# A change to a kernel

A Trainium2 kernel in raw Bass. Each change is traced through the code before it is run; then its result is given, and at the end why.

## The inputs

From the reference program:

~~~python
kernel_name = 'mk_seq_preln_d2_jaxref_r8_2b0eb3'
~~~

The reference program's inputs, by name, type and shape:

~~~text
L0_attn_x: float32 [4, 1024, 128]
L0_attn_ln1_g: float32 [128]
L0_attn_ln1_b: float32 [128]
L0_attn_Wq: float32 [128, 1024]
L0_attn_bq: float32 [1024]
L0_attn_Wk: float32 [128, 1024]
L0_attn_bk: float32 [1024]
L0_attn_Wv: float32 [128, 1024]
L0_attn_bv: float32 [1024]
L0_attn_Wg: float32 [128, 1024]
L0_attn_bg: float32 [1024]
L0_attn_decay_logit: float32 [16]
L0_attn_Wo: float32 [1024, 128]
L0_attn_bo: float32 [128]
L0_attn_ln2_g: float32 [128]
L0_attn_ln2_b: float32 [128]
L0_attn_W1: float32 [128, 512]
L0_attn_b1: float32 [512]
L0_attn_W2: float32 [512, 128]
L0_attn_b2: float32 [128]
L0_ffn_Wg: float32 [128, 16]
L0_ffn_bg: float32 [16]
L0_ffn_bias: float32 [16]
L0_ffn_W1: float32 [16, 128, 256]
L0_ffn_b1: float32 [16, 256]
L0_ffn_W2: float32 [16, 256, 128]
L0_ffn_b2: float32 [16, 128]
L1_attn_Wq: float32 [128, 128]
L1_attn_bq: float32 [128]
L1_attn_Wk: float32 [128, 128]
L1_attn_bk: float32 [128]
L1_attn_Wv: float32 [128, 128]
L1_attn_bv: float32 [128]
L1_attn_Wo: float32 [128, 128]
L1_attn_bo: float32 [128]
L1_ffn_Wq: float32 [128, 128]
L1_ffn_bq: float32 [128]
L1_ffn_Wk: float32 [128, 128]
L1_ffn_bk: float32 [128]
L1_ffn_Wv: float32 [128, 128]
L1_ffn_bv: float32 [128]
L1_ffn_Wo: float32 [128, 128]
L1_ffn_bo: float32 [128]
L1_ffn_Wg: float32 [128, 8]
L1_ffn_bg: float32 [8]
L1_ffn_W1: float32 [8, 128, 512]
L1_ffn_b1: float32 [8, 512]
L1_ffn_W2: float32 [8, 512, 128]
L1_ffn_b2: float32 [8, 128]
L1_ffn_g1: float32 [128]
L1_ffn_be1: float32 [128]
L1_ffn_g2: float32 [128]
L1_ffn_be2: float32 [128]
~~~

## The kernel

This version passes the check below. Parts that the changes do not touch are left out, as marked.

~~~python
import numpy as np
import concourse.bass as bass
from concourse import mybir
from contextlib import ExitStack, contextmanager
F32 = mybir.dt.float32
F32R = mybir.dt.float32r
U32 = mybir.dt.uint32
ALU = mybir.AluOpType
ACT = mybir.ActivationFunctionType
AX = mybir.AxisListType
B, L, D = 4, 1024, 128
P = 128
NT = L // P
HALF = 512
NH = L // HALF
TPH = HALF // P
CH = 16 * 64 // P
FF = 512 // P
HEADS, DH = 16, 8
GH = 4
NG = HEADS // GH
GR = GH * DH
VE = DH + 1
VW = 32
ROWS_QK = 3 * DH + 1
PART_STORES = 6
KT = 64
KM = KT // GR
EPS = 1e-5
# ... lines 30 to 36 left out
NCOLS = at
ROWS = {name: i for i, name in enumerate(("bo", "b2", "att0_bv", "att0_bo", "att1_bv", "att1_bo",
                                          "g1", "be1", "g2", "be2"))}
GATES = {name: i for i, name in enumerate(("moe0_bg", "moe0_bias", "moe1_bg"))}
FIRST_LOADS = 12
INV = 8
PLACES = 8
SLOT_TILES = 80
# ... lines 45 to 49 left out
NCONSTS = at
@contextmanager
def stage(nc, *names):
    with ExitStack() as ctx:
        sems = [ctx.enter_context(nc.semaphore(n)) for n in names]
        with nc.Block() as block:
            yield (block, *sems)
        numbers = sorted(s.num for s in sems)
        first = 0
        for n in range(1, len(numbers) + 1):
            if n == len(numbers) or numbers[n] != numbers[n - 1] + 1:
                nc.gpsimd.sem_clear(range(numbers[first], numbers[n - 1] + 1))
                first = n
        nc.all_engine_barrier()
def chain(eng, sem):
    done = [0]
    def link(ins):
        done[0] += 1
        ins.then_inc(sem, 1)
        eng.wait_ge(sem, done[0])
    return link
NORM = ("step", "var_ready", "std_ready", "tile_ready", "turned", "y_copied")
def norm_vector(dve, t, sems, src, dst, twice=None, row_gain=None, row_shift=None):
# ... lines 73 to 77 left out
        last = dve.bn_stats(t["stats"][:, i, :], src[:, i, :])
    link(last)
    for i in range(NT):
        last = dve.bn_aggr(t["mv"][:, i, :], t["stats"][:, i, :])
    link(last)
    last = dve.tensor_scalar(t["var"][:, 0, :], t["mv"][:, :, 1], EPS, None, ALU.add)
    if twice is not None:
        last = dve.tensor_scalar(t["var"][:, 1, :], t["mv"][:, :, 1], 1 + EPS, EPS * EPS, ALU.mult, ALU.add)
# ... lines 86 to 92 left out
    for way, to in ((1, twice), (0, dst)):
        if to is None:
            continue
        for i in range(NT):
            last = dve.tensor_scalar(to[:, i, :], src[:, i, :], t["mv"][:, i, 0:1], t["rstd"][:, way, i:i + 1],
                                     ALU.subtract, ALU.mult)
            if row_gain is None and way == ways - 1:
                last.then_inc(tile_ready, 1)
    if row_gain is not None:
# ... lines 102 to 104 left out
def norm_scalar_root(act, t, sems, ways=1):
    act.wait_ge(sems[1], 1)
    act.activation(t["std"][:, 0:ways, :], t["var"][:, 0:ways, :], ACT.Sqrt).then_inc(sems[2], 1)
def norm_scalar_copy(act, t, sems, dst_t, gain=None, shift=None, bank0=0):
    turned, y_copied = sems[4:6]
    for h in range(NH):
        act.wait_ge(turned, TPH * (h + 1))
        out, bank = dst_t[:, h * HALF:(h + 1) * HALF], t["psum"][:, bank0 + h, :]
        if gain is None:
            act.activation(out, bank, ACT.Copy).then_inc(y_copied, 1)
        else:
            act.activation(out, bank, ACT.Identity, scale=gain, bias=shift).then_inc(y_copied, 1)
def norm_tensor(pe, t, sems, dst, bank0=0):
    for i in range(NT):
        pe.wait_ge(sems[3], i + 1)
        pe.transpose(t["psum"][:, bank0 + i // TPH, (i % TPH) * P:(i % TPH + 1) * P], dst[:, i, :],
                     t["ident"][:, :]).then_inc(sems[4], 1)
def split_inputs(act, t, sems, high):
    for h in range(NH):
        act.wait_ge(sems[5], h + 1)
        s = slice(h * HALF, (h + 1) * HALF)
        act.activation(t["y_high"][:, s], t["y_f"][:, s], ACT.Copy).then_inc(high, 1)
def take_low_inputs(dve, t, high):
    for h in range(NH):
        dve.wait_ge(high, h + 1)
        s = slice(h * HALF, (h + 1) * HALF)
        dve.tensor_tensor(t["y_low"][:, s], t["y_f"][:, s], t["y_high"][:, s].bitcast(F32), ALU.subtract)
def recurrence_start(nc, t, w):
    with stage(nc, *NORM, "high", "w_high") as (block, *sems, high, w_high):
        @block.sync
        def _(sp):
            sp.wait_ge(t["first_loaded"], 16 * (FIRST_LOADS - 4))
        @block.vector
        def _(dve):
            norm_vector(dve, t, sems, t["x"](), t["xn"], twice=t["yn"])
            for i in range(4):
                dve.wait_ge(w_high, i + 1)
                dve.tensor_tensor(w.low[:, i, :], t["ffh"][:, i, :], w.high[:, i, :].bitcast(F32),
                                  ALU.subtract)
            take_low_inputs(dve, t, high)
        @block.scalar
        def _(act):
            norm_scalar_root(act, t, sems, 2)
            act.wait_ge(t["weights_loaded"], 16 * 4)
            for i in range(4):
                act.activation(w.high[:, i, :], t["ffh"][:, i, :], ACT.Copy).then_inc(w_high, 1)
            norm_scalar_copy(act, t, sems, t["y_f"], t["col"]("ln1_g"), t["col"]("ln1_b"))
            split_inputs(act, t, sems, high)
        @block.tensor
        def _(pe):
            norm_tensor(pe, t, sems, t["yn"])
def recurrence(nc, t, w):
    units = [(c, h) for c in range(CH) for h in range(NH)]
    NB, LAG, BANKS = 3, 2, 6
    psum, col = t["psum"], t["col"]
    with stage(nc, *NORM, "proj_done", "act_used", "dve_used", "scanned", "gated", "out_done", "x_added", "x_summed") as \
            (block, *sems, proj_done, act_used, dve_used, scanned, gated, out_done, x_added, x_summed):
        @block.tensor
        def _(pe):
            def project(u):
                c, h = units[u]
                for i, m in enumerate((2, 1, 3, 0)):
                    n = 4 * u + i
                    if n >= BANKS:
                        u0, i0 = divmod(n - BANKS, 4)
                        pe.wait_ge(dve_used if i0 % 2 else act_used, 2 * u0 + i0 // 2 + 1)
                    for k, (a, y) in enumerate(((w.high, "y_high"), (w.high, "y_low"), (w.low, "y_high"))):
                        last = pe.matmul(psum[:, n % BANKS, :], a[:, m, c * P:(c + 1) * P],
                                         t[y][:, h * HALF:(h + 1) * HALF], start=(k == 0), stop=(k == 2))
                    last.then_inc(proj_done, 1)
            def output(u):
                c, h = units[u]
                pe.wait_ge(gated, u + 1)
                for i in range(TPH):
                    last = pe.matmul(psum[:, BANKS + h, i * P:(i + 1) * P], t["gated"][:, u % NB, i * P:(i + 1) * P],
                                     w.o[:, c, :], start=(c == 0 and i == 0), stop=(c == CH - 1),
                                     skip_group_check=True)
                last.then_inc(out_done, 1)
            for u in range(len(units) + LAG):
# ... lines 184 to 204 left out
        def _(dve):
            for u, (c, h) in enumerate(units):
# ... lines 207 to 213 left out
                if h:
                    dve.wait_ge(scanned, u)
                start = t["state"][:, (u - 1) % 2, HALF - 1:HALF] if h else 0.0
                dve.tensor_tensor_scan(t["state"][:, u % 2, :], t["decay"][:, c:c + 1].to_broadcast([P, HALF]),
                                       t["kv"][:, u % 2, :], start, ALU.mult, ALU.add).then_inc(scanned, 1)
                dve.wait_ge(proj_done, 4 * u + 4)
# ... lines 220 to 223 left out
            for h in range(NH):
                dve.wait_ge(out_done, len(units) - NH + h + 1)
                s = slice(h * TPH, (h + 1) * TPH)
                dve.scalar_tensor_tensor(t["x2"][:, s, :], psum[:, BANKS + h, :].rearrange("p (a d) -> p a d", d=D),
                                         64 ** -0.5, t["x2"][:, s, :], ALU.mult, ALU.add).then_inc(x_summed, 1)
# ... lines 229 to 231 left out
        def _(pool):
            pool.tensor_tensor(t["x2"][:, :, :], t["xn"][:, :, :], t["row"]("bo"), ALU.add).then_inc(x_added, 1)
            for u in range(len(units)):
                pool.wait_ge(scanned, u + 1)
                pool.wait_ge(dve_used, 2 * u + 2)
                if u >= NB:
                    pool.wait_ge(out_done, u - NB + 1)
                pool.tensor_tensor(t["gated"][:, u % NB, :], t["state"][:, u % 2, :], t["qg"][:, u % 2, :],
                                   ALU.mult).then_inc(gated, 1)
def feed_forward(nc, t, w):
    psum, col = t["psum"], t["col"]
    with stage(nc, *NORM, "high", "hidden", "gelued", "out_done", "x_step") as \
            (block, *sems, high, hidden, gelued, out_done, x_step):
        @block.tensor
        def _(pe):
            for n in range(FF * NH):
                f, h = n // NH, n % NH
                if n >= 4:
                    pe.wait_ge(gelued, n - 3)
                pe.matmul(psum[:, n % 4, :], w.w1[:, f * P:(f + 1) * P], t["y_t"][:, h * HALF:(h + 1) * HALF],
                          start=True, stop=True).then_inc(hidden, 1)
            norm_tensor(pe, t, sems, t["yn"], 4)
            pe.wait_ge(gelued, FF * NH)
# ... lines 255 to 261 left out
        def _(act):
            norm_scalar_root(act, t, sems, 2)
            for n in range(FF * NH):
                f, h = n // NH, n % NH
                act.wait_ge(hidden, n + 1)
                act.activation(t["ffh"][:, f, h * HALF:(h + 1) * HALF], psum[:, n % 4, :], ACT.Gelu,
                               bias=col("b1", f)).then_inc(gelued, 1)
            norm_scalar_copy(act, t, sems, t["y_f"], t["col"]("ln1_g"), t["col"]("ln1_b"), 4)
            split_inputs(act, t, sems, high)
        @block.gpsimd
        def _(pool):
            link = chain(pool, x_step)
            link(pool.tensor_tensor(t["x"](), t["x"](), t["x2"][:, :, :], ALU.add))
            link(pool.tensor_tensor(t["x"](), t["x"](), t["row"]("b2"), ALU.add))
        @block.vector
        def _(dve):
            norm_vector(dve, t, sems, t["x_next"](), t["xn"], twice=t["yn"])
            take_low_inputs(dve, t, high)
            dve.wait_ge(x_step, 2)
            for h in range(NH):
                dve.wait_ge(out_done, TPH * (h + 1))
                s = slice(h * TPH, (h + 1) * TPH)
                dve.tensor_tensor(t["x"](h * TPH, TPH), psum[:, 6 + h, :].rearrange("p (a d) -> p a d", d=D),
                                  t["x"](h * TPH, TPH), ALU.add)
def pick_two(dve, link, t, layer, E, to_exp, exped):
    lg, mx, ix, sel, wt, tmp = (t[k] for k in ("lg", "mx8", "ix8", "sel", "wt", "tmp2"))
    L3 = [P, B * NT, E]
    if layer:
        link(dve.tensor_reduce(tmp[:, :, 0], lg[:, :, :], AX.X, ALU.max))
        dve.tensor_tensor(lg[:, :, :], lg[:, :, :], tmp[:, :, 0:1].to_broadcast(L3), ALU.subtract).then_inc(to_exp, 1)
        dve.wait_ge(exped, 1)
        link(dve.tensor_reduce(tmp[:, :, 0], lg[:, :, :], AX.X, ALU.add))
        link(dve.reciprocal(tmp[:, :, 1], tmp[:, :, 0]))
        link(dve.tensor_tensor(lg[:, :, :], lg[:, :, :], tmp[:, :, 1:2].to_broadcast(L3), ALU.mult))
    for i in range(B * NT):
        last = dve.max(mx[:, i, :], lg[:, i, :])
    link(last)
    for i in range(B * NT):
        last = dve.max_index(ix[:, i, :], mx[:, i, :], lg[:, i, :])
# ... lines 301 to 306 left out
    else:
        dve.tensor_tensor(tmp[:, :, 0], mx[:, :, 1], mx[:, :, 0], ALU.subtract).then_inc(to_exp, 1)
        dve.wait_ge(exped, 1)
        link(dve.tensor_scalar(tmp[:, :, 0], tmp[:, :, 1], 1.0, None, ALU.add))
        link(dve.reciprocal(wt[:, :, 0], tmp[:, :, 0]))
        link(dve.tensor_tensor(wt[:, :, 1], tmp[:, :, 1], wt[:, :, 0], ALU.mult))
def route(nc, t, layer, E, tiles):
    psum, T, TE = t["psum"], B * NT, B * NT * E
# ... lines 315 to 317 left out
    iota = t["iota"]
    with stage(nc, "step", "to_exp", "exped", "both_ready", "counted") as \
            (block, step, to_exp, exped, both_ready, counted):
        @block.scalar
        def _(act):
            act.wait_ge(to_exp, 1)
            if layer:
                act.activation(lg[:, :, :], lg[:, :, :], ACT.Exp).then_inc(exped, 1)
            else:
                act.activation(t["tmp2"][:, :, 1], t["tmp2"][:, :, 0], ACT.Exp).then_inc(exped, 1)
        @block.tensor
        def _(pe):
            pe.wait_ge(both_ready, 1)
            both_flat = both[:, :, :].rearrange("p t e -> p (t e)")
            pe.matmul(psum[:, 0, 0:TE], t["before"][:, :], both_flat, start=True, stop=True)
            pe.matmul(psum[:, 1, 0:TE], t["ones"][:, :], both_flat, start=True, stop=True).then_inc(counted, 1)
        @block.vector
        def _(dve):
            link = chain(dve, step)
            pick_two(dve, link, t, layer, E, to_exp, exped)
            experts_row = iota[:, 0:E].unsqueeze(1).to_broadcast(L3)
            dve.tensor_tensor(oh0[:, :, :], experts_row, sel[:, :, 0:1].to_broadcast(L3), ALU.is_equal)
# ... lines 340 to 366 left out
def floor(dve, link, x, lowest):
    link(dve.tensor_scalar(x, x, -lowest, None, ALU.add))
    link(dve.tensor_scalar(x, x, float(3 * 2 ** 22), None, ALU.add))
    link(dve.tensor_scalar(x, x, -float(3 * 2 ** 22), None, ALU.add))
def invert(nc, t, tiles):
    psum, T = t["psum"], B * NT
# ... lines 373 to 396 left out
        def _(pe):
            for n in range(pairs):
                if n % G == 0:
                    pe.wait_ge(lo_ready, n // G + 1)
                pe.wait_ge(hi_ready, n + 1)
                last = pe.matmul(psum[:, 2, 0:tiles], t["lo_hot"][:, (n // G) % 2, n % G, :],
                                 t["hi_hot"][:, n % (2 * G), 0:tiles], start=(n == 0), stop=(n == pairs - 1))
                last.then_inc(used, 1)
def expert_tiles(nc, t, tiles, F, func):
    psum, W1, W2, B1 = t["psum"], 0, F * P, 2 * F * P
    B2 = B1 + F
    NX, NST = PLACES, 3
    with stage(nc, "staged", "turned", "x_ready", "hidden", "activated", "y_done", "y_ready",
# ... lines 410 to 415 left out
        def _(pool):
            for i in range(tiles):
                if i >= NX:
                    pool.wait_ge(turned, i - NX + 1)
                pool.indirect_dma_start(t["x_in"][:, i % NX, :], None, t["n_rows"],
                                        bass.IndirectOffsetOnAxis(ap=t["token_of"][:, i:i + 1], axis=0))\
                    .then_inc(gathered[i % NX], 16)
        @block.sync
        def _(sp):
            for i in range(tiles):
                sp.wait_ge(y_ready, i + 1)
                sp.dma_start(t["answers"][i * P:(i + 1) * P, :], t["y_out"][:, i % NX, :]).then_inc(stored[i % NX], 16)
            for i in range(tiles - NX, tiles):
                sp.wait_ge(stored[i % NX], 16 * (i // NX + 1))
        @block.tensor
        def _(pe):
            def turn(i):
                pe.wait_ge(gathered[i % NX], gathers[i % NX] + 16 * (i // NX + 1))
                if i >= 2:
                    pe.wait_ge(x_ready, i - 1)
                pe.transpose(psum[:, i % 2, 0:P], t["x_in"][:, i % NX, :], t["ident"][:, :]).then_inc(turned, 1)
            def up(i):
                pe.wait_ge(x_ready, i + 1)
                pe.wait_ge(staged, i + 1)
                if i >= 2:
                    pe.wait_ge(activated, F * (i - 1))
                for f in range(F):
                    last = pe.matmul(psum[:, 2 + i % 2, f * P:(f + 1) * P],
                                     t["stage"][:, i % NST, W1 + f * P:W1 + (f + 1) * P], t["x_t"][:, i % 2, :],
                                     start=True, stop=True)
                last.then_inc(hidden, 1)
            def down(i):
                pe.wait_ge(activated, F * (i + 1))
                if i >= 2:
                    pe.wait_ge(y_ready, i - 1)
                for f in range(F):
                    last = pe.matmul(psum[:, 4 + i % 2, 0:P], t["hid"][:, i % 2, f, :],
                                     t["stage"][:, i % NST, W2 + f * P:W2 + (f + 1) * P],
                                     start=(f == 0), stop=(f == F - 1))
                last.then_inc(y_done, 1)
# ... lines 456 to 463 left out
        def _(act):
            for i in range(tiles):
                act.wait_ge(hidden, i + 1)
                if i >= 2:
                    act.wait_ge(y_done, i - 1)
                for f in range(F):
                    act.activation(t["hid"][:, i % 2, f, :], psum[:, 2 + i % 2, f * P:(f + 1) * P], func,
                                   bias=t["stage"][:, i % NST, B1 + f:B1 + f + 1]).then_inc(activated, 1)
        @block.vector
        def _(dve):
            def x_copy(i):
                dve.wait_ge(turned, i + 1)
                if i >= 2:
                    dve.wait_ge(hidden, i - 1)
                dve.tensor_copy(t["x_t"][:, i % 2, :], psum[:, i % 2, 0:P]).then_inc(x_ready, 1)
            def y_copy(i):
                dve.wait_ge(y_done, i + 1)
                if i >= NX:
                    dve.wait_ge(stored[i % NX], 16 * (i // NX))
                dve.tensor_tensor(t["y_out"][:, i % NX, :], psum[:, 4 + i % 2, 0:P],
                                  t["stage"][:, i % NST, B2:B2 + P], ALU.add).then_inc(y_ready, 1)
            def stage_weights(i):
                e = dve.value_load(t["expert_of"][0:1, i:i + 1], min_val=0, max_val=t["E"] - 1)
                if i >= NST:
                    dve.wait_ge(y_ready, i - NST + 1)
                dve.tensor_copy(t["stage"][:, i % NST, :], t["ew"][:, bass.ds(e, 1), :]
                                .rearrange("p a c -> p (a c)")).then_inc(staged, 1)
# ... lines 491 to 498 left out
def fetch(pool, t, b):
    for i in range(NT):
        for k in range(2):
            pool.indirect_dma_start(t["back"][:, b % 2, i, k, :], None, t["answers"],
                                    bass.IndirectOffsetOnAxis(ap=t["slot_of"][:, b * NT + i, k:k + 1], axis=0))\
                .then_inc(t["fetched"], 16)
            t["fetches"] += 16
def combine(dve, t, b, copied, mixed, out, base):
    dve.tensor_copy(t["w_now"][:, :, :], t["wt"][:, bass.ds(b * NT, NT), :]).then_inc(copied, 1)
    dve.wait_ge(copied, 1)
    for i in range(NT):
        dve.scalar_tensor_tensor(t["mixed"][:, i, :], t["back"][:, b % 2, i, 0, :], t["w_now"][:, i, 0:1],
                                 base(i, 1).rearrange("p a d -> p (a d)"), ALU.mult, ALU.add).then_inc(mixed, 1)
    for i in range(NT):
        dve.wait_ge(mixed, i + 1)
        dve.scalar_tensor_tensor(out(i, 1).rearrange("p a d -> p (a d)"), t["back"][:, b % 2, i, 1, :],
                                 t["w_now"][:, i, 1:2], t["mixed"][:, i, :], ALU.mult, ALU.add).then_inc(mixed, 1)
    dve.wait_ge(mixed, 2 * NT)
def gate_logits(nc, t, w, layer, b, E, src, row_gain=None, row_shift=None):
    with stage(nc, *NORM, "done", "logit_step", "stored") as (block, *sems, done, logit_step, stored):
        @block.sync
        def _(sp):
            sp.wait_ge(sems[3], NT)
            sp.dma_start(t["n_rows"][bass.ds(b * L, L), :].rearrange("(i p) d -> p i d", p=P),
                         t["xn"][:, :, :]).then_inc(stored, 16)
            sp.wait_ge(stored, 16)
        if layer == 1:
            @block.gpsimd
            def _(pool):
                pool.wait_ge(sems[3], NT)
                pool.tensor_copy(t["n_view"](), t["xn"][:, :, :])
        @block.scalar
        def _(act):
            norm_scalar_root(act, t, sems)
            norm_scalar_copy(act, t, sems, t["y_t"])
        @block.tensor
        def _(pe):
            norm_tensor(pe, t, sems, t["xn"])
            for i in range(NT):
                pe.wait_ge(sems[5], i // TPH + 1)
                last = pe.matmul(t["psum"][:, 2, i * E:(i + 1) * E], t["y_t"][:, i * P:(i + 1) * P],
                                 w.gate[layer][:, 0:E], start=True, stop=True)
            last.then_inc(done, 1)
        @block.vector
        def _(dve):
            norm_vector(dve, t, sems, src, t["xn"], row_gain=row_gain, row_shift=row_shift)
            v = t["lg"][:, bass.ds(b * NT, NT), :]
            dve.wait_ge(done, 1)
            dve.tensor_tensor(v, t["psum"][:, 2, 0:NT * E].rearrange("p (t e) -> p t e", e=E),
                              t["grow"](f"moe{layer}_bg", E), ALU.add).then_inc(logit_step, 1)
            if layer == 0:
                dve.wait_ge(logit_step, 1)
                dve.tensor_tensor(v, v, t["grow"]("moe0_bias", E), ALU.add)
def finish(nc, t, b):
    xn, x2, x = t["xn"], t["x2"], t["x"]
    with stage(nc, *NORM, "copied", "mixed", "added") as (block, *sems, copied, mixed, added):
        @block.sync
        def _(sp):
            for h in range(NH):
                sp.wait_ge(added, h + 1)
                sp.dma_start(t["out_v"][b, :, h * TPH:(h + 1) * TPH, :], x(h * TPH, TPH))\
                    .then_inc(t["out_stored"], 16)
        @block.gpsimd
        def _(pool):
            if b + 1 < B:
                fetch(pool, t, b + 1)
                pool.wait_ge(t["fetched"], t["fetches"])
        @block.scalar
        def _(act):
            norm_scalar_root(act, t, sems)
        @block.vector
        def _(dve):
            combine(dve, t, b, copied, mixed, lambda i, n: xn[:, i:i + n, :], t["n_view"])
            norm_vector(dve, t, sems, xn, x2, row_gain=t["row"]("g2"), row_shift=t["row"]("be2"))
            dve.wait_ge(sems[3], NT)
            for h in range(NH):
                dve.tensor_tensor(x(h * TPH, TPH), x(h * TPH, TPH), x2[:, h * TPH:(h + 1) * TPH, :],
                                  ALU.add).then_inc(added, 1)
def attention_inputs(nc, t, w, layer, a, b):
    psum, col = t["psum"], t["col"]
    wq, wk, wqr, wkr, wv, wo = w.att[layer]
    jobs = [(k, h) for k in range(2) for h in range(NH)]
    with stage(nc, *NORM, "proj_done", "rot_used", "summed", "high", "low", "v_done", "rot_a", "copied", "mixed") as \
            (block, *sems, proj_done, rot_used, summed, high, low, v_done, rot_a, copied, mixed):
        stored, before = t["parts_stored"], PART_STORES * 16 * (B * layer + b)
        @block.sync
        def _(sp):
            for k, (first, second, third) in enumerate((("qh", "qh", "ql"), ("kh", "kl", "kh"))):
                for i, part in enumerate((first, second, third)):
                    sp.wait_ge(low if part in ("ql", "kl") else high, NH * (k + 1))
                    sp.dma_start(t["parts"][b, k, :, i * DH:(i + 1) * DH, :],
                                 a[part][:, :].bitcast(F32)).then_inc(stored, 16)
        @block.tensor
        def _(pe):
            norm_tensor(pe, t, sems, t["xn"], 6)
            for n, (k, h) in enumerate(jobs):
                if n >= 2:
                    pe.wait_ge(rot_used, n - 1)
                pe.wait_ge(sems[5], h + 1)
                for i, m in enumerate(((wq, wqr), (wk, wkr))[k]):
                    pe.matmul(psum[:, 2 * (n % 2) + i, :], m, t["y_t"][:, h * HALF:(h + 1) * HALF],
                              start=True, stop=True).then_inc(proj_done, 1)
            for i in range(NT):
                last = pe.matmul(psum[:, 4 + i // TPH, (i % TPH) * P:(i % TPH + 1) * P], t["y_t"][:, i * P:(i + 1) * P],
                                 wv, start=True, stop=True)
                if i % TPH == TPH - 1:
                    last.then_inc(v_done, 1)
        @block.vector
        def _(dve):
            if layer == 0:
                combine(dve, t, b, copied, mixed, t["x"], t["x"])
            norm_vector(dve, t, sems, t["x"](), t["xn"])
            for n, (k, h) in enumerate(jobs):
                s = slice(h * HALF, (h + 1) * HALF)
                name = "qk"[k]
                dve.wait_ge(proj_done, 2 * n + 1)
                if n >= 2:
                    dve.wait_ge(summed, n - 1)
                    dve.wait_ge(low, n - 1)
                dve.scalar_tensor_tensor(a["ra"][:, n % 2, :], psum[:, 2 * (n % 2), :], col(f"att{layer}_b{name}"),
                                         t["cos"][:, s], ALU.add, ALU.mult).then_inc(rot_a, 1)
                dve.wait_ge(proj_done, 2 * n + 2)
                dve.scalar_tensor_tensor(a["rb"][:, n % 2, :], psum[:, 2 * (n % 2) + 1, :],
                                         col(f"att{layer}_b{name}r"), t["sin"][:, s],
                                         ALU.add, ALU.mult).then_inc(rot_used, 1)
                dve.wait_ge(rot_a, n + 1)
                dve.wait_ge(rot_used, n + 1)
                dve.tensor_tensor(a["rot"][:, n % 2, :], a["ra"][:, n % 2, :], a["rb"][:, n % 2, :],
                                  ALU.add).then_inc(summed, 1)
            for h in range(NH):
                dve.wait_ge(v_done, h + 1)
                bias = t["rows"][:, ROWS[f"att{layer}_bv"]:ROWS[f"att{layer}_bv"] + 1, :].to_broadcast([P, TPH, D])
                dve.tensor_tensor(t["v_ext"][:, b * NT + h * TPH:b * NT + (h + 1) * TPH, 0:HEADS * VE]
                                  .rearrange("p i (h c) -> p i h c", c=VE)[:, :, :, 0:DH],
                                  psum[:, 4 + h, :].rearrange("p (i h d) -> p i h d", i=TPH, d=DH),
                                  bias.rearrange("p i (h d) -> p i h d", d=DH), ALU.add)
        @block.gpsimd
        def _(pool):
            def take_low(n):
                k, h = jobs[n]
                s = slice(h * HALF, (h + 1) * HALF)
                hi, lo = ((a["qh"], a["ql"]), (a["kh"], a["kl"]))[k]
                pool.wait_ge(high, n + 1)
                if before:
                    pool.wait_ge(stored, before)
                pool.tensor_tensor(lo[:, s], a["rot"][:, n % 2, :], hi[:, s].bitcast(F32),
                                  ALU.subtract).then_inc(low, 1)
            if layer == 0 and b + 1 < B:
                fetch(pool, t, b + 1)
            if b == B - 1:
                pool.memset(a["qs"][:, :, :].bitcast(F32), 0.0)
                pool.memset(a["ks"][:, :, :, :].bitcast(F32), 0.0)
            pool.wait_ge(sems[3], NT)
            pool.tensor_tensor(t["sum"](), (t["x"]() if layer == 0 else t["xn"][:, :, :]),
                               t["row"](f"att{layer}_bo"), ALU.add)
            for n in range(len(jobs)):
                take_low(n)
            if layer == 0 and b + 1 < B:
                pool.wait_ge(t["fetched"], t["fetches"])
        @block.scalar
        def _(act):
            norm_scalar_root(act, t, sems)
            norm_scalar_copy(act, t, sems, t["y_t"], bank0=6)
            for n, (k, h) in enumerate(jobs):
                s = slice(h * HALF, (h + 1) * HALF)
                act.wait_ge(summed, n + 1)
                if before:
                    act.wait_ge(stored, before)
                act.activation((a["qh"], a["kh"])[k][:, s], a["rot"][:, n % 2, :], ACT.Copy).then_inc(high, 1)
UN = GH * NT
NKF = 4
NP = 3 * GH
S_BANK, NS = 0, 3
M_BANK, NM = 3, 4
O_BANK = 7
STEPS = NH * NT
LEAD = 24
UH = UN // NH
WARM = 8
GROUPS = B * NG
def fill_plan():
    plan = [[] for _ in range(GROUPS * STEPS + 8)]
    first = [("max", *divmod(u, UN), k) for u in range(LEAD) for k in range(2)]
    first.insert(2 * UH + 4, ("turn_max", 0, 0, 0))
    for u in range(LEAD, GROUPS * UN):
        s = (u - LEAD) // 2
        plan[s] += [("max", *divmod(u, UN), k) for k in range(2)]
    for g in range(GROUPS):
        for h in range(NH):
            if g or h:
                plan[STEPS * g + NT * h - 3].append(("turn_max", g, h, 0))
        for h in range(NH):
            plan[STEPS * g + NT * (h + 1) + 1].append(("turn_out", g, h, 0))
        if g % NG == NG - 1:
            s = STEPS * (g + 1)
            plan[s + 3] += [("turn_o", g // NG, h, 0) for h in range(NH)]
            plan[s + 5] += [("project", g // NG, h, 0) for h in range(NH)]
    return first, plan
def attention(nc, t, w, layer, a):
    psum = t["psum"]
    first, plan = fill_plan()
    fills = first + [f for at in plan for f in at]
    number = {f: n for n, f in enumerate(fills)}
    by_act = [f[0] == "turn_o" for f in fills]
    nsteps = GROUPS * STEPS
    heads = ((2, 0), (3, 1))
    units = [j for _ in range(NT) for step in range(2) for j in heads[step]]
    def place(u):
        return u // GH, units[u]
    with stage(nc, "loaded0", "loaded1", "loaded2", "loaded3", "row0", "row1", "filled", "used", "turned",
               "merged", "scored", "exped", "weighed", "out_copied", "recip", "o_copied") as \
            (block, loaded0, loaded1, loaded2, loaded3, row0, row1, filled, used, turned,
             merged, scored, exped, weighed, out_copied, recip, o_copied):
        loaded, row = (loaded0, loaded1, loaded2, loaded3), (row0, row1)
        @block.sync
        def _(sp):
            def load(g):
                if g >= NKF:
                    sp.wait_ge(scored, GH * STEPS * (g - NKF + 1))
                b, h0, n = g // NG, (g % NG) * GH, g % NKF
                if b == B - 1:
                    sp.wait_ge(t["parts_stored"], PART_STORES * 16 * B * (layer + 1))
                for j in range(GH):
                    r = slice(GR * j, GR * j + ROWS_QK)
                    sp.dma_start(a["qs"][r, n, :].bitcast(F32), t["parts"][b, 0, h0 + j, :, :]).then_inc(loaded[n], 16)
                    sp.dma_start(a["ks"][r, n, j % KM, :].bitcast(F32), t["parts"][b, 1, h0 + j, :, :])\
                        .then_inc(loaded[n], 16)
            def store_maxima(g, h):
                sp.wait_ge(turned, NH * g + h + 1)
                r = ROWS_QK - 1
                sp.dma_start(a["qs"][r:P:GR, g % NKF, h * HALF:(h + 1) * HALF].bitcast(F32)
                             .rearrange("r (i c) -> r i c", c=P), a["m_row"][:, h, :].bitcast(F32)).then_inc(row[h], 16)
            for g in range(3):
                load(g)
            for g in range(GROUPS):
                for h in range(NH):
                    store_maxima(g, h)
                if g + 3 < GROUPS:
                    load(g + 3)
        @block.tensor
        def _(pe):
            made = [0]
            def ring(n):
                if n >= NM:
                    m = n - NM
                    if by_act[m]:
                        pe.wait_ge(o_copied, sum(by_act[:m + 1]))
                    else:
                        pe.wait_ge(used, m + 1 - sum(by_act[:m + 1]))
                return M_BANK + n % NM
            def fill(f):
                kind, g, u, k = f
                n = number[f]
                assert made[0] == n
                made[0] += 1
                bank = ring(n)
                if kind == "max":
                    i, j = place(u)
                    if (u, k) == (0, 0):
                        pe.wait_ge(loaded[g % NKF], 16 * 2 * GH * (g // NKF + 1))
                    r = slice(j // KM * KT, (j // KM + 1) * KT)
                    pe.matmul(psum[:, bank, :], a["qs"][r, g % NKF, i * P:(i + 1) * P],
                              a["ks"][r, g % NKF, j % KM, k * HALF:(k + 1) * HALF], start=True, stop=True).then_inc(filled, 1)
                elif kind == "turn_max":
                    pe.wait_ge(merged, NH * g + u + 1)
                    pe.transpose(psum[0:UH, bank, 0:P], a["mx"][:, g % 2, UH * u:UH * (u + 1)], t["ident"][:, :])\
                        .then_inc(filled, 1)
                elif kind == "turn_out":
                    pe.wait_ge(out_copied, NH * g + u + 1)
                    for i in range(TPH):
                        last = pe.transpose(psum[:, bank, i * P:(i + 1) * P], a["o_raw"][:, u, i * P:(i + 1) * P],
                                            t["ident"][:, :])
                    last.then_inc(filled, 1)
                elif kind == "turn_o":
                    done = number["turn_out", NG * g + NG - 1, u, 0] + 1
                    pe.wait_ge(used, done - sum(by_act[:done]))
                    for i in range(TPH):
                        last = pe.transpose(psum[:, bank, i * P:(i + 1) * P], a["o"][:, u * TPH + i, :], t["ident"][:, :])
                    last.then_inc(filled, 1)
                else:
                    pe.wait_ge(o_copied, NH * g + u + 1)
                    for i in range(TPH):
                        c = (u * TPH + i) * P
                        last = pe.matmul(psum[:, bank, i * P:(i + 1) * P], t["y_t"][:, c:c + P], w.att[layer][5],
                                         start=True, stop=True)
                    last.then_inc(filled, 1)
            def score(s, j):
                g, (h, i) = s // STEPS, divmod(s % STEPS, NT)
                n = GH * s + j
                if i == 0 and j == 0:
                    pe.wait_ge(row[h], 16 * (g + 1))
                if n >= NS:
                    pe.wait_ge(exped, n - NS + 1)
                r = slice(j // KM * KT, (j // KM + 1) * KT)
                pe.matmul(psum[:, S_BANK + n % NS, :], a["ks"][r, g % NKF, j % KM, i * P:(i + 1) * P],
                          a["qs"][r, g % NKF, h * HALF:(h + 1) * HALF], start=True, stop=True).then_inc(scored, 1)
            def weigh(s):
                g, (h, i) = s // STEPS, divmod(s % STEPS, NT)
                b, h0 = g // NG, (g % NG) * GH
                pe.wait_ge(exped, GH * (s + 1))
                if i == 0 and (g or h):
                    pe.wait_ge(out_copied, NH * g + h)
                for j in range(GH):
                    last = pe.matmul(psum[GR * j:GR * j + VW, O_BANK, :], t["v_ext"][:, b * NT + i, VE * (h0 + j):VE * (h0 + j) + VW],
                                     a["p"][:, (GH * s + j) % NP, :], start=(i == 0), stop=(i == NT - 1))
                last.then_inc(weighed, 1)
            def more(todo):
                if todo and todo[0][0] == "max":
                    fill(todo.pop(0))
            for n, f in enumerate(first):
                fill(f)
                if n >= len(first) - 2 * WARM and n % 2:
                    pe.matmul(psum[:, S_BANK, 0:HALF // 2], w.att[layer][5], t["y_t"][:, 0:HALF // 2], start=True, stop=True)
            for s in range(nsteps):
                todo = list(plan[s])
                score(s, 0)
                more(todo)
                score(s, 1)
                more(todo)
                score(s, 2)
                more(todo)
                score(s, 3)
                more(todo)
                if s:
                    weigh(s - 1)
                for f in todo:
                    fill(f)
            weigh(nsteps - 1)
            for at in plan[nsteps:]:
                for f in at:
                    fill(f)
        @block.scalar
        def _(act):
            def copy_out(g, h):
                act.wait_ge(weighed, STEPS * g + NT * (h + 1))
                if g:
                    act.wait_ge(filled, number["turn_out", g - 1, h, 0] + 1)
                act.activation(a["o_raw"][:, h, :], psum[:, O_BANK, :], ACT.Copy).then_inc(out_copied, 1)
            def copy_o(b):
                for h in range(NH):
                    act.wait_ge(filled, number["turn_o", b, h, 0] + 1)
                    bank = M_BANK + number["turn_o", b, h, 0] % NM
                    act.activation(t["y_t"][:, h * HALF:(h + 1) * HALF], psum[:, bank, :], ACT.Copy)\
                        .then_inc(o_copied, 1)
            act.wait_ge(t["parts_stored"], PART_STORES * 16 * B * (layer + 1))
            for s in range(nsteps):
                for j in range(GH):
                    n = GH * s + j
                    if j == 0 and s >= NP // GH:
                        act.wait_ge(weighed, s - NP // GH + 1)
                    act.wait_ge(scored, n + 1)
                    act.activation(a["p"][:, n % NP, :], psum[:, S_BANK + n % NS, :], ACT.Exp, scale=DH ** -0.5)\
                        .then_inc(exped, 1)
                    if j == 2 and s and s % NT == 0:
                        copy_out((s - 1) // STEPS, (s - 1) % STEPS // NT)
                if s % (NG * STEPS) == 3 and s > STEPS:
                    copy_o(s // (NG * STEPS) - 1)
            copy_out(GROUPS - 1, NH - 1)
            copy_o(B - 1)
        @block.vector
        def _(dve):
            recips = 0
            for n, (kind, g, u, k) in enumerate(fills):
                bank = M_BANK + n % NM
                if kind == "turn_o":
                    continue
                dve.wait_ge(filled, n + 1)
                if kind == "max":
                    i, j = place(u)
                    c = UH * (i // TPH) + TPH * j + i % TPH
                    dve.tensor_reduce(a["mh"][:, g % 2, c, k:k + 1], psum[:, bank, :], AX.X, ALU.max).then_inc(used, 1)
                    if (u % UH, k) == (UH - 1, 1):
                        h = u // UH
                        dve.wait_ge(used, n + 1 - sum(by_act[:n + 1]))
                        dve.tensor_reduce(a["mx"][:, g % 2, UH * h:UH * (h + 1)], a["mh"][:, g % 2, UH * h:UH * (h + 1), :],
                                          AX.X, ALU.max).then_inc(merged, 1)
                elif kind == "turn_max":
                    if g:
                        dve.wait_ge(row[u], 16 * g)
                    dve.tensor_copy(a["m_row"][:, u, :], psum[0:UH, bank, 0:P]).then_inc(turned, 1)
                    dve.wait_ge(turned, NH * g + u + 1)
                    dve.sem_inc(used, 1)
                elif kind == "turn_out":
                    out = psum[:, bank, :].rearrange("p (i j c) -> p i j c", i=TPH, j=GH)
                    recips += 1
                    dve.reciprocal(a["rs"][:, recips % 2, :, :], out[:, :, :, DH]).then_inc(recip, 1)
                    dve.wait_ge(recip, recips)
                    o = a["o"][:, u * TPH:(u + 1) * TPH, (g % NG) * GR:(g % NG + 1) * GR]\
                        .rearrange("p i (j c) -> p i j c", c=DH)
                    dve.tensor_tensor(o, out[:, :, :, 0:DH],
                                      a["rs"][:, recips % 2, :, :].unsqueeze(3).to_broadcast([P, TPH, GH, DH]),
                                      ALU.mult).then_inc(used, 1)
                else:
                    v = a["sum"][g](u * TPH, TPH)
                    dve.tensor_tensor(v, psum[:, bank, :].rearrange("p (a d) -> p a d", d=D), v, ALU.add).then_inc(used, 1)
class Weights:
    pass
def build(nc, x_in, cols_in, rows_in, gates_in, ident_in, cos_in, sin_in, w0_in, wo_in, w1_in, w2_in,
          att_in, gate_in, consts_in, moe0_in, moe1_in, out):
    with ExitStack() as ctx:
        names = {}
        def sb(name, shape, dt=F32, where=ctx):
            names[name] = names.get(name, 0) + 1
            return where.enter_context(nc.sbuf_tensor(f"{name}_{names[name]}", shape, dt))
        t = {}
        t["psum"] = ctx.enter_context(nc.psum_tensor("psum", [P, 8, HALF], F32))
        for name in ("xn", "x2"):
            t[name] = sb(name, [P, NT, D])
        x_all, n_all = sb("x_all", [P, B * NT, D]), sb("n_all", [P, B * NT, D])
        t["y_t"] = sb("y_t", [P, L])
        cols, rows, gates = sb("cols", [P, NCOLS]), sb("rows", [P, len(ROWS), D]), sb("gates", [P, len(GATES), 16])
        t["rows"] = rows
        t["ident"] = sb("ident", [P, P])
        t["parts"] = nc.dram_tensor("qk_parts", [B, 2, HEADS, ROWS_QK, L], F32).ap()
        t["moe_loaded"] = ctx.enter_context(nc.semaphore("moe_loaded"))
        t["weights_loaded"] = ctx.enter_context(nc.semaphore("weights_loaded"))
        t["first_loaded"] = ctx.enter_context(nc.semaphore("first_loaded"))
        t["decay"] = sb("decay", [P, CH])
        t["stats"], t["mv"] = sb("stats", [P, NT, 6]), sb("mv", [P, NT, 2])
        for name in ("var", "std", "rstd", "tmp"):
            t[name] = sb(name, [P, 2, NT])
        t["col"] = lambda name, i=0: cols[:, COLS[name][0] + i:COLS[name][0] + i + 1]
        t["row"] = lambda name: rows[:, ROWS[name]:ROWS[name] + 1, :].to_broadcast([P, NT, D])
        t["grow"] = lambda name, E: gates[:, GATES[name]:GATES[name] + 1, 0:E].to_broadcast([P, NT, E])
        w = Weights()
        att = sb("att", [P, 2, 6, P])
        w.att = [[att[:, i, k, :] for k in range(6)] for i in range(2)]
        gate_w = sb("gate_w", [P, 2, 16])
        w.gate = [gate_w[:, i, :] for i in range(2)]
        t["wt"], t["w_now"] = sb("wt", [P, B * NT, 2]), sb("w_now", [P, NT, 2])
        t["n_rows"] = nc.dram_tensor("n_rows", [B * L, D], F32).ap()
        t["answers"] = nc.dram_tensor("answers", [SLOT_TILES * P, D], F32).ap()
        t["slot_of"] = sb("slot_of", [P, B * NT, 2], U32)
        t["parts_stored"], t["out_stored"] = (ctx.enter_context(nc.semaphore(n)) for n in ("parts_stored", "out_stored"))
        t["gathered"] = [ctx.enter_context(nc.semaphore(f"gathered{i}")) for i in range(PLACES)]
        t["gathers"] = [0] * PLACES
        t["fetched"], t["fetches"] = ctx.enter_context(nc.semaphore("fetched")), 0
        def view(tiles, b):
            return lambda i=0, n=NT: tiles[:, bass.ds(b * NT + i, n), :]
        x_v = x_in.rearrange("b (i p) d -> p (b i) d", p=P)
        with stage(nc, "loaded") as (block, loaded):
            @block.sync
            def _(sp):
                for to, of in ((x_all[:, 0:NT, :], x_v[:, 0:NT, :]), (cols[:, :], cols_in), (t["ident"][:, :], ident_in)):
                    sp.dma_start(to, of).then_inc(loaded, 16)
                sp.wait_ge(loaded, 48)
            @block.scalar
            def _(act):
                act.wait_ge(loaded, 48)
                lo, hi = COLS["decay"]
                act.activation(t["decay"][:, :], cols[:, lo:hi], ACT.Sigmoid)
        t["out_v"] = out.rearrange("b (i p) d -> b p i d", p=P)
        experts = ctx.enter_context(ExitStack())
        def room_for_experts(E, F):
            t["ew"] = sb("ew", [P, E, 2 * F * P + F + D], where=experts)
        def load_experts(layer):
            nc.sync.dma_start(t["ew"][:, :, :], (moe0_in, moe1_in)[layer]).then_inc(t["moe_loaded"], 16)
        room_for_experts(16, 2)
        with ExitStack() as scope:
            w.high, w.low = (sb(n, [P, 4, CH * P], F32R, where=scope) for n in ("w_high", "w_low"))
            w.o = wo = sb("wo", [P, CH, D], where=scope)
            w.w1, w.w2 = sb("w1", [P, FF * P], where=scope), sb("w2", [P, FF, D], where=scope)
            for name, n in (("v", 2), ("g", 2), ("kv", 2), ("state", 2), ("qg", 2), ("gated", 3)):
                t[name] = sb(name, [P, n, HALF], where=scope)
            t["ffh"] = sb("ffh", [P, FF, L], where=scope)
            t["yn"], t["y_f"] = sb("yn", [P, NT, D], where=scope), sb("y_f", [P, L], where=scope)
            t["y_high"], t["y_low"] = (sb(n, [P, L], F32R, where=scope) for n in ("y_high", "y_low"))
            loads = [(t["ffh"][:, i, :], w0_in[i]) for i in range(4)]
            loads += [(wo[:, :, :], wo_in), (w.w1[:, :], w1_in), (w.w2[:, :, :], w2_in)]
            loads += [(x_all[:, NT:B * NT, :], x_v[:, NT:B * NT, :]), (rows[:, :, :], rows_in), (gates[:, :, :], gates_in),
                      (att[:, :, :, :], att_in), (gate_w[:, :, :], gate_in)]
            assert len(loads) == FIRST_LOADS and FF == 4 and L == CH * P
            for n, (to, of) in enumerate(loads):
                nc.sync.dma_start(to, of).then_inc(t["weights_loaded" if n < 4 else "first_loaded"], 16)
            load_experts(0)
            t["x"] = view(x_all, 0)
            recurrence_start(nc, t, w)
            with nc.Fori(0, B) as b:
                t["x"], t["x_next"] = view(x_all, b), view(x_all, (b + 1) % B)
                recurrence(nc, t, w)
                feed_forward(nc, t, w)
        def mixture(layer, E, F, func, tiles, prepare):
            W, T = 2 * F * P + F + D, B * NT
            with ExitStack() as scope:
                t["E"] = E
                for name in ("lg", "oh0", "oh1", "both", "pos"):
                    t[name] = sb(name, [P, T, E], where=scope)
                for name in ("cnt", "upto", "over"):
                    t[name] = sb(name, [P, E, T], where=scope)
                for name in ("per", "end", "base"):
                    t[name] = sb(name, [P, 16], where=scope)
                consts = sb("consts", [P, NCONSTS], where=scope)
                for name, (lo, hi) in CONSTS.items():
                    t[name] = consts[:, lo:hi]
                t["mx8"], t["ix8"] = sb("mx8", [P, T, 8], where=scope), sb("ix8", [P, T, 8], U32, where=scope)
                t["sel"], t["tmp2"] = sb("sel", [P, T, 2], where=scope), sb("tmp2", [P, T, 2], where=scope)
                t["ended"], t["who"] = sb("ended", [1, tiles, E], where=scope), sb("who", [1, tiles], where=scope)
                t["expert_of"] = sb("expert_of", [1, tiles], U32, where=scope)
# ... lines 997 to 1013 left out
        def fetch_first(scope):
            t["back"] = sb("back", [P, 2, NT, 2, D], where=scope)
            t["mixed"] = sb("mixed", [P, NT, D], where=scope)
            with stage(nc) as (block,):
                @block.gpsimd
                def _(pool):
                    fetch(pool, t, 0)
                    pool.wait_ge(t["fetched"], t["fetches"])
        mixture(0, 16, 2, ACT.Relu, 80, lambda b: gate_logits(nc, t, w, 0, b, 16, t["x"]()))
        experts.close()
        for layer in range(2):
            with ExitStack() as scope:
                a = {}
                t["v_ext"] = sb("v_ext", [P, B * NT, HEADS * VE + VW - VE], where=scope)
                a["qs"] = sb("qs", [P, NKF, L], F32R, where=scope)
                a["ks"] = sb("ks", [P, NKF, KM, L], F32R, where=scope)
                a["mx"] = sb("mx", [P, 2, UN], where=scope)
                a["mh"] = sb("mh", [P, 2, UN, 2], where=scope)
                a["m_row"] = sb("m_row", [UH, NH, P], F32R, where=scope)
                a["rs"] = sb("rs", [P, 2, TPH, GH], where=scope)
                target = (x_all, n_all)[layer]
                with ExitStack() as inner:
# ... lines 1036 to 1038 left out
                    for name in ("ra", "rb", "rot"):
                        a[name] = sb(name, [P, 2, HALF], where=inner)
                    with stage(nc, "loaded", "row_set", "rows_stored") as (block, loaded, row_set, rows_stored):
                        @block.sync
                        def _(sp):
                            sp.dma_start(t["cos"][:, :], cos_in).then_inc(loaded, 16)
                            sp.dma_start(t["sin"][:, :], sin_in).then_inc(loaded, 16)
                            if layer == 0:
                                sp.wait_ge(row_set, 2)
                                for b in range(B):
                                    for k, name in enumerate(("ra", "rb")):
                                        sp.dma_start(t["parts"][b, k, :, ROWS_QK - 1, :].rearrange("h (a c) -> h a c", a=2),
                                                     a[name][0:HEADS, :, :]).then_inc(rows_stored, 16)
                                sp.wait_ge(rows_stored, 16 * 2 * B)
                            sp.wait_ge(loaded, 32)
                        if layer == 0:
                            @block.vector
                            def _(dve):
                                dve.memset(a["ra"][0:HEADS, :, :], 0.0).then_inc(row_set, 1)
                                dve.memset(a["rb"][0:HEADS, :, :], -1.0).then_inc(row_set, 1)
                        @block.gpsimd
                        def _(pool):
                            pool.memset(t["v_ext"][:, :, :], 1.0)
                    if layer == 0:
                        fetch_first(inner)
                    for b in range(B):
                        t["x"], t["sum"] = view(x_all, b), view(target, b)
                        attention_inputs(nc, t, w, layer, a, b)
                a["p"] = sb("p", [P, NP, HALF], where=scope)
                a["o_raw"] = sb("o_raw", [P, NH, HALF], where=scope)
                a["o"] = t["x2"]
                a["sum"] = [view(target, b) for b in range(B)]
# ... lines 1071 to 1083 left out
    def cols(a):
        return np.reshape(a, (-1, P)).T
    def swap(a):
        s = np.reshape(a, (*a.shape[:-1], HEADS, 2, DH // 2))
        return np.reshape(s[..., ::-1, :], a.shape)
    c = np.zeros((P, NCOLS), np.float32)
    r = np.arange(P)
    def put(name, a):
        c[:, COLS[name][0]:COLS[name][1]] = a
# ... lines 1093 to 1123 left out
    def expert_weights(name):
        w1, w2, b1, b2 = (i[name + n] for n in ("W1", "W2", "b1", "b2"))
        e = w1.shape[0]
        return np.concatenate([
            w1.transpose(1, 0, 2), np.reshape(np.reshape(w2, (e, -1, P, D)).transpose(2, 0, 1, 3), (P, e, -1)),
            np.reshape(b1, (e, -1, P)).transpose(2, 0, 1), np.broadcast_to(b2[None], (P, e, D))], 2)
# ... lines 1130 to 1140 left out
def kernel(**inputs):
    import concourse.bacc as bacc
    from concourse.bass_utils import run_bass_kernel_spmd
    nc = bacc.Bacc("TRN2", target_bir_lowering=False, num_devices=1, dynamic_dma_scratch_size=2048)
    arrays = {f"in_{k}": v for k, v in layout({k: np.asarray(v) for k, v in inputs.items()}).items()}
    args = [nc.dram_tensor(k, v.shape, mybir.dt.from_np(v.dtype), kind="ExternalInput").ap() for k, v in arrays.items()]
    out = nc.dram_tensor("out", (B, L, D), F32, kind="ExternalOutput").ap()
    build(nc, *args, out)
    return run_bass_kernel_spmd(nc, [arrays], core_ids=[0]).results[0]["out"]
~~~

## The check

Each version is built for the chip and then run in the instruction-level simulator with its race detector on. The run must end, and the outputs must be finite and agree with the reference within bounds. A version can fail by a data race, a semaphore race, a deadlock, NaN or inf, wrong values, a read of memory that it has not written, or a refusal by the build. The simulator fills memory that was never written with NaN and refuses most reads of bytes that still belong to an earlier tile.

## Change 1, to the kernel above

~~~diff
--- before.py
+++ after.py
@@ -673,6 +673,7 @@
 O_BANK = 7
 STEPS = NH * NT
 LEAD = 24
+QUARTER = HALF // 2
 UH = UN // NH
 WARM = 8
 GROUPS = B * NG
@@ -792,16 +793,21 @@
                 r = slice(j // KM * KT, (j // KM + 1) * KT)
                 pe.matmul(psum[:, S_BANK + n % NS, :], a["ks"][r, g % NKF, j % KM, i * P:(i + 1) * P],
                           a["qs"][r, g % NKF, h * HALF:(h + 1) * HALF], start=True, stop=True).then_inc(scored, 1)
-            def weigh(s):
+            def weigh(s, part):
                 g, (h, i) = s // STEPS, divmod(s % STEPS, NT)
                 b, h0 = g // NG, (g % NG) * GH
-                pe.wait_ge(exped, GH * (s + 1))
-                if i == 0 and (g or h):
-                    pe.wait_ge(out_copied, NH * g + h)
+                q = slice(part * QUARTER, (part + 1) * QUARTER)
+                if part == 0:
+                    pe.wait_ge(exped, GH * (s + 1))
+                    if i == 0 and (g or h):
+                        pe.wait_ge(out_copied, NH * g + h)
                 for j in range(GH):
-                    last = pe.matmul(psum[GR * j:GR * j + VW, O_BANK, :], t["v_ext"][:, b * NT + i, VE * (h0 + j):VE * (h0 + j) + VW],
-                                     a["p"][:, (GH * s + j) % NP, :], start=(i == 0), stop=(i == NT - 1))
-                last.then_inc(weighed, 1)
+                    last = pe.matmul(psum[GR * j:GR * j + VW, O_BANK, q],
+                                     t["v_ext"][:, b * NT + i, VE * (h0 + j):VE * (h0 + j) + VW],
+                                     a["p"][:, (GH * s + j) % NP, q], start=(i == 0 and part == 0), stop=(i == NT - 1),
+                                     skip_group_check=True)
+                if part == 1:
+                    last.then_inc(weighed, 1)
             def more(todo):
                 if todo and todo[0][0] == "max":
                     fill(todo.pop(0))
@@ -815,15 +821,18 @@
                 more(todo)
                 score(s, 1)
                 more(todo)
+                if s:
+                    weigh(s - 1, 0)
                 score(s, 2)
                 more(todo)
                 score(s, 3)
                 more(todo)
                 if s:
-                    weigh(s - 1)
+                    weigh(s - 1, 1)
                 for f in todo:
                     fill(f)
-            weigh(nsteps - 1)
+            for part in range(2):
+                weigh(nsteps - 1, part)
             for at in plan[nsteps:]:
                 for f in at:
                     fill(f)
~~~

### Trace

1. The diff, in order.
 - Constants: `QUARTER = HALF // 2` = 256, at module level.
 - `weigh(s)` becomes `weigh(s, part)`. It adds a column slice `q`, keeps the two waits (`exped`, `out_copied`) on part 0 only, sets `start=(i == 0 and part == 0)`, adds `skip_group_check=True`, and increments `weighed` on part 1 only. It touches PSUM bank 7 (`O_BANK`), `a["p"]` and `t["v_ext"]`.
 - Step loop: `weigh(s - 1, 0)` goes between score 1 and score 2. `weigh(s - 1, 1)` takes the old place after score 3.
 - Tail: `weigh(nsteps - 1, part)` for parts 0 and 1.

2. Shapes and coverage. Part 0 has `q` = 0:256 and part 1 has 256:512, so together they fill the 512 columns of bank 7. Despite its name, `QUARTER` is half of a bank, and `range(2)` matches it. The output `psum[GR * j:GR * j + VW, O_BANK, q]` covers partitions 32j to 32j+31 and 256 fp32 = 1024 bytes, inside one bank. The stationary operand is `v_ext` [128, 32] and the moving one is `p` [128, 256]. Both are F32 in SBUF and the output is in PSUM, as TensorE needs. Output start partitions 0, 32, 64, 96 are unchanged. `HALF` is defined at the top, before `QUARTER`. The name `q` collides with nothing used inside `weigh`.

3. Written bits at a group's start. Does part 1 at i = 0, which carries `start=False`, add to the previous group's sums? Take s = 8 (g = 0, h = 1, i = 0). Part 0, j = 0 has start=True. The Trainium skill's PSUM page says that such a matmul clears the bits of the whole 2 KiB bank in the quadrants it writes, including columns it does not write. Thus the bits of columns 256:512 in quadrant 0 become clear. j = 1, 2, 3 do the same for quadrants 1, 2, 3. Part 1 for each j then finds clear bits, overwrites, and sets them. The old data of group 0 in columns 256:512 is replaced, not summed. For s = 0 the same argument covers never-written PSUM: the first access to columns 256:512 is an overwrite.

4. Can another start=True fall into the same bank and quadrant between the parts, or after them inside the group? Between the parts come score(s, 2), score(s, 3) and `max` fills. Scores use banks `S_BANK + n % NS` = 0 to 2, and fills use `M_BANK + n % NM` = 3 to 6. The warm-up matmul writes bank 0. None touches bank 7. Within `weigh`, j = 1's start clears quadrant 1 only, since M = 32 fills exactly one quadrant. At i = 1..7 no part has start, so both halves accumulate. Had start stayed `i == 0` for both parts, part 1 would have cleared the bits of part 0's columns and lost i = 0's term; the condition `and part == 0` excludes this.

5. Stop flags. At i = 7, part 0 has stop=True and part 1 still follows without start. The skill states that the last flag behaves like no flag on the hardware. The group check is switched off by `skip_group_check=True`; `output(u)` in `recurrence` issues matmuls in the same form, with start only on the first column block and stop on each last one. Arithmetic per element stays the sum over the same eight i.

6. Data readiness of `a["p"]`. Weigh(s-1, 0) waits `exped` ≥ 4s. For s = 1 that is 4: exps n = 0..3 wrote slots 0..3, all four read. For s = 100, it is 400: n = 396..399, slots 0..3. Part 1 has no wait but is later on the same PE stream, after that wait, so its slots are ready too. For the tail, weigh(255, 0) waits 1024, the total count of exps.

7. Reuse of `a["p"]` under part 1. Does the exp overwrite a slot after part 0 but before part 1? The exp at step s waits `weighed` ≥ s - 2, because NP // GH = 3. At s = 3 it needs 1, which comes from `last` of weigh(0, 1) only. Slots 0..3 are reused by n = 12..15, and both halves of weigh(0) are finished then: the TensorE page says matmuls complete in program order, so the increment on j = 3 of part 1 covers the seven before it. `weighed` still rises by one per step, 256 in all, so the thresholds keep their meaning.

8. Bank 7 between PE and ScalarE. `copy_out(g, h)` waits `weighed` ≥ 16g + 8(h+1). For the first copy that is 8, reached when weigh(7, 1) ends, so both column halves are complete. The next write to bank 7 is weigh(8, 0), whose guard `if i == 0 and (g or h)` waits `out_copied` ≥ 1. Weigh(8, 1) follows it in the stream. At s = 16 the wait is `out_copied` ≥ 2. The last copy_out needs 256, after which nothing in this stage writes bank 7. No read overlaps a write.

9. Deadlock by the earlier wait. In step s, weigh(s-1, 0) now stands before score(s, 2) and asks exps up to 4s-1. These need scores up to 4s-1, all issued in step s-1. ScalarE at step s-1 needs `weighed` ≥ s-3, from weigh(s-4, 1), issued in PE step s-3. Moreover score(s, 2), n = 4s+2, already waited `exped` ≥ 4s, so the new position blocks on a count that was required there anyhow.

10. Deadlock over `out_copied`. Weigh(8, 0) sits in PE step 9 and needs copy_out 0, done by ScalarE in step 8 after j = 2. That needs score(8, 2), issued in PE step 8, and `weighed` ≥ 8, from weigh(7, 1) at the end of step 8. To reach it, score(8, 3), n = 35, waits `exped` ≥ 33, which is exp(8, 0), before the copy in ScalarE's order. The cycle is open. At g > 0, copy_out also waits `filled` for the previous group's turn_out, at plan step 16(g-1) + 8(h+1) + 1: for g = 1, h = 0 that is step 9, against the copy at step 24.

11. Step 67, with copy_o(0). ScalarE waits for turn_o, which PE fills at the end of step 67. Before that lies weigh(66, 0), needing exps up to step 66, and score(67, 3), needing `exped` ≥ 269, which is exp(67, 0). Both precede copy_o in ScalarE's order. Turn_o itself waits on `used` from VectorE, whose waits concern only `filled`, `row`, `turned`, `recip` and its own `used`.

12. Fill order. `more(todo)` is still called four times per step and the rest follow `weigh(s - 1, 1)`. The sequence of fills is the same, so `assert made[0] == n` and the ring waits hold. For the turn_out fill at s = 9, `out_copied` ≥ 1 was already required by weigh(8, 0) in that step.

13. Weighing up: no fault was found. The riskiest new access is part 1's write at i = 0 without start; it is closed by `start=(i == 0 and part == 0)` together with the bank-wide clearing of bits per quadrant. The forecast is that the version passes. Residual doubt lies in the treatment of the flags, which `output(u)` also relies on.

Verdict before the run: it passes the check (chance of passing: 95 in 100).

### Result

The version passed the check. It also gave the right result on a Trainium2 chip.

## Why change 1 passed

A near version produced NaN or inf:

~~~text
NonfiniteError: rs_1 has 16 nonfinite elements, 0.09765625%
~~~

From that version to this one:

~~~diff
--- before.py
+++ after.py
@@ -805,5 +805,5 @@
                     last = pe.matmul(psum[GR * j:GR * j + VW, O_BANK, q],
                                      t["v_ext"][:, b * NT + i, VE * (h0 + j):VE * (h0 + j) + VW],
-                                     a["p"][:, (GH * s + j) % NP, q], start=(i == 0), stop=(i == NT - 1),
+                                     a["p"][:, (GH * s + j) % NP, q], start=(i == 0 and part == 0), stop=(i == NT - 1),
                                      skip_group_check=True)
                 if part == 1:
~~~

The easiest place to break was the first key tile, i = 0, now written to bank 7 as two column halves. `start=(i == 0 and part == 0)` keeps it right. The PSUM skill page gives the deciding rule: a start matmul clears the written bits of the whole 2 KiB bank in its quadrant. Part 0, one per head on its own quadrant `GR * j:GR * j + VW`, clears both halves. Part 1 finds clear bits and overwrites, and from i = 1 both add.

The near version had `start=(i == 0)`. Its part 1 cleared the bits that part 0 had just set in columns 0:256. At i = 1, part 0 then overwrote instead of adding, so the term of key tile 0 vanished from numerators and from the sum in channel `DH`. `rs` holds `dve.reciprocal(...)` of that sum. Likely, for a few queries nearly all weight lay in the first 128 keys, the remaining exponentials underflowed to zero, and the reciprocal became inf, as `rs_1 has 16 nonfinite elements` reports. The message does not name the zero sum. Most other queries in that half would be finite but wrong.

`weighed` rises only on part 1, after all eight matmuls, so the copy-out and the reuse of `a["p"]` stay ordered.

The trace in hindsight. The forecast was right. Steps 3 and 4 decided it; step 4 even named the near version's fault, the loss of the i = 0 term. Step 3 has a false aside: "For s = 0 the same argument covers never-written PSUM". Bank 7 was written before: `norm_tensor(pe, t, sems, t["xn"], 6)` in `attention_inputs` puts its transposes in banks 6 and 7. The conclusion stands, since the start matmul clears the bits of either kind of data. The counts in steps 6 to 11 hold on recounting. The result settles step 13's doubt about the treatment of the flags, and the chip run gave the right result as well.

To carry over. When one accumulation is split into column parts that share a PSUM bank and quadrant and whose matmuls are interleaved, check that no matmul but the first issued there carries start, and that no later start falls in that bank and quadrant before the sums are complete.
